# A change to a kernel

A Trainium2 kernel in Tile for eight cores. Each change is traced through the code before it is run; then its result is given, and at the end why.

## The inputs

From the reference program:

~~~python
kernel_name = 'mk_prb_d1_jaxref_r4_aa847f'
_drawn_inputs = setup_float32
def setup_float32(seed: int=0):
    np.random.seed(seed)
    _w = jnp.asarray
    def _L0_attn_setup():
        import jax, jax.numpy as jnp
        import numpy as np
        import math
        THETA = 500.0
        SCALE = 1.0
        NUM_HEADS = 16
        def apply_rope(t, theta=THETA, scale=SCALE):
            D = t.shape[-1]
            L = t.shape[-2]
            half = D // 2
            freqs = 1.0 / theta ** (jnp.arange(half, dtype=jnp.float32) / half)
            angles = scale * jnp.arange(L, dtype=jnp.float32)[:, None] * freqs[None, :]
            cos = jnp.cos(angles)
            sin = jnp.sin(angles)
            t1, t2 = (t[..., :half], t[..., half:])
            return jnp.concatenate([t1 * cos - t2 * sin, t1 * sin + t2 * cos], axis=-1)
        key = jax.random.key(0)
        k1, k2, k3 = jax.random.split(key, 3)
        B, L, Dm = (2, 1024, 256)
        x = jax.random.normal(k1, (B, L, Dm), dtype=jnp.float32)
        w_qkv = jax.random.normal(k2, (Dm, 3 * Dm), dtype=jnp.float32) * (1.0 / math.sqrt(Dm))
        b_qkv = jnp.zeros((3 * Dm,), dtype=jnp.float32)
        w_out = jax.random.normal(k3, (Dm, Dm), dtype=jnp.float32) * (1.0 / math.sqrt(Dm))
        b_out = jnp.zeros((Dm,), dtype=jnp.float32)
        return {'x': x, 'w_qkv': w_qkv, 'b_qkv': b_qkv, 'w_out': w_out, 'b_out': b_out}
    _L0_attn_in = _L0_attn_setup()
    def _L0_ffn_setup():
        import jax, jax.numpy as jnp
        import numpy as np
        B, S, D, T = (4, 1024, 256, 8)
        key = jax.random.key(0)
        k1, k2, k3, k4 = jax.random.split(key, 4)
        x = jax.random.normal(k1, (B, S, D), dtype=jnp.float32)
        tile_sigs = jax.random.normal(k2, (T, D), dtype=jnp.float32)
        bound = 1.0 / np.sqrt(D)
        W = jax.random.uniform(k3, (T, D, D), minval=-bound, maxval=bound, dtype=jnp.float32)
        b = jax.random.uniform(k4, (T, D), minval=-bound, maxval=bound, dtype=jnp.float32)
        return {'x': x, 'tile_sigs': tile_sigs, 'W': W, 'b': b}
    _L0_ffn_in = _L0_ffn_setup()
    _d = {'L0_attn_x': _L0_attn_in['x'], 'L0_attn_w_qkv': _L0_attn_in['w_qkv'], 'L0_attn_b_qkv': _L0_attn_in['b_qkv'], 'L0_attn_w_out': _L0_attn_in['w_out'], 'L0_attn_b_out': _L0_attn_in['b_out'], 'L0_ffn_tile_sigs': _L0_ffn_in['tile_sigs'], 'L0_ffn_W': _L0_ffn_in['W'], 'L0_ffn_b': _L0_ffn_in['b']}
    _x0 = _d['L0_attn_x']
    _d['L0_attn_x'] = jax.random.normal(jax.random.fold_in(jax.random.key(0), 1), (2, 2048, 256), dtype=_x0.dtype)
    del _x0
    return _d
def setup_float32(seed=0):
    import zlib
    import numpy as np
    out = dict(_drawn_inputs(seed))
    spreads = {'L0_attn_b_qkv': (0.0, 0.1), 'L0_attn_b_out': (0.0, 0.1)}
    factors = {}
    for name, (base, spread) in spreads.items():
        noise = np.random.default_rng([zlib.crc32(name.encode()), seed]).standard_normal(out[name].shape)
        drawn = base * np.exp(spread * noise) if base else spread * noise
        out[name] = jnp.asarray(drawn.astype(out[name].dtype))
    for name, factor in factors.items():
        out[name] = (out[name] * factor).astype(out[name].dtype)
    return out
def setup_inputs():
    return {k: jnp.asarray(v).astype(jnp.bfloat16) for k, v in setup_float32(0).items()}
~~~

## The kernel

This version passes the check below.

~~~python
import numpy as np
import ml_dtypes
from contextlib import ExitStack
import concourse.bass as bass
import concourse.tile as tile
from concourse import mybir
from concourse.replica_groups import get_cc_xor_peer_info
dt = mybir.dt
A = mybir.AluOpType
AF = mybir.ActivationFunctionType
BF = dt.bfloat16
F32 = dt.float32
PSUM = bass.MemoryType.PSUM
ET = mybir.EngineType
L = 2048
D = 256
H = 16
NCH = 4
QB = 256
NQB = 2
def input_shard_spec():
    return {"L0_attn_x": ("core_a", None, None)}
def _rope_table():
    half = 8
    freqs = (1.0 / np.float32(500.0) ** (np.arange(half, dtype=np.float32) / np.float32(half))).astype(np.float32)
    ang = (np.arange(L, dtype=np.float32)[:, None] * freqs[None, :]).astype(np.float32)
    cos, sin = np.cos(ang), np.sin(ang)
    i = np.arange(128) % 8
    blk = (np.arange(128) % 32) // 8
    tab = np.empty((NCH, 128, 512), np.float32)
    for g in range(NCH):
        tok = np.concatenate([g * 512 + 4 * np.arange(128) + j for j in range(4)])
        c, s = cos[tok].T[i], sin[tok].T[i]
        b = blk[:, None]
        tab[g] = np.where(b < 2, c, np.where(b == 2, s, -s))
    return tab.astype(ml_dtypes.bfloat16)
def _rope_sum():
    m = np.zeros((128, 128), np.float32)
    for s in range(4):
        for i in range(8):
            for ob, ibs in ((0, (0, 3)), (1, (1, 2)), (2, (1, 2)), (3, (0, 3))):
                for ib in ibs:
                    m[32 * s + 8 * ib + i, 32 * s + 8 * ob + i] = 1.0
    return m.astype(ml_dtypes.bfloat16)
def kernel(tc, ins, outs):
    nc = tc.nc
    x = ins["L0_attn_x"][0]
    wqkv = ins["L0_attn_w_qkv"]
    bqkv = ins["L0_attn_b_qkv"]
    wout = ins["L0_attn_w_out"]
    bout = ins["L0_attn_b_out"]
    sigs = ins["L0_ffn_tile_sigs"]
    W = ins["L0_ffn_W"]
    fb = ins["L0_ffn_b"]
    out = outs[0]
    tk_d = nc.inline_tensor(_rope_table(), name="ropetab")
    cm = np.zeros((128, 384), np.float32)
    cm[:, 0:128] = np.eye(128)
    cm = cm.astype(ml_dtypes.bfloat16)
    even = (np.arange(128) // 32) % 2 == 0
    cm[:, 128:256] = _rope_sum() * even
    cm[:, 256:384] = _rope_sum() * ~even
    cm_d = nc.inline_tensor(cm, name="cmats")
    im = np.zeros((128, 16), np.float32)
    im[:, 0:8] = np.arange(8)
    im[:, 10] = 1e-5
    iota_d = nc.inline_tensor(im, name="iota8")
    with ExitStack() as es:
        cp = es.enter_context(tc.tile_pool(name="const", bufs=1))
        wk = es.enter_context(tc.tile_pool(name="work", bufs=2))
        pp = es.enter_context(tc.tile_pool(name="pbuf", bufs=7))
        ps = es.enter_context(tc.tile_pool(name="ps", bufs=2, space=PSUM))
        pa = es.enter_context(tc.tile_pool(name="pa", bufs=2, space=PSUM))
        pacc = es.enter_context(tc.tile_pool(name="pacc", bufs=1, space=PSUM))
        def aux(shape=(128, 512), dtype=F32):
            return pa.tile(list(shape), dtype, name="aux", tag="aux")
        es.enter_context(tc.manual_schedule(engines={ET.PE, ET.DVE, ET.Pool, ET.Activation}))
        pid = nc.sync.partition_id()
        xs = [cp.tile([128, 4, D], BF, name=f"xs{g}") for g in range(NCH)]
        tk = [cp.tile([128, 512], BF, name=f"tk{g}") for g in range(NCH)]
        chunk = [(pid + g) % 4 for g in range(NCH)]
        def load_x(g):
            nc.sync.dma_start(out=xs[g][:], in_=x[bass.ds(chunk[g] * 512, 512), :].rearrange("(p j) d -> p j d", j=4))
        def load_tk(g):
            nc.sync.dma_start(out=tk[g][:], in_=tk_d[bass.ds(chunk[g], 1), :, :][0])
        cmt = cp.tile([128, 384], BF, name="cmt")
        ident = cmt[:, 0:128]
        rsum = [cmt[:, 128:256], cmt[:, 256:384]]
        wq_s = cp.tile([128, 2, 768], BF, name="wq_s")
        bq1 = cp.tile([1, 768], BF, name="bq1")
        im_s = cp.tile([128, 16], F32, name="im_s")
        iota = im_s[:, 0:8]
        load_x(0)
        nc.scalar.dma_start(out=wq_s[:, :, 0:512], in_=wqkv[:, 0:512].rearrange("(c p) n -> p c n", p=128))
        nc.scalar.dma_start(out=bq1[:], in_=bqkv[:].unsqueeze(0))
        nc.scalar.dma_start(out=im_s[:], in_=iota_d[:, :])
        nc.scalar.dma_start(out=cmt[:], in_=cm_d[:, :])
        load_tk(0)
        nc.sync.dma_start(out=wq_s[:, :, 512:768], in_=wqkv[:, 512:768].rearrange("(c p) n -> p c n", p=128))
        warm = cp.tile([128, 512], BF, name="warm")
        nc.vector.memset(warm[:], 1.0)
        ones = cp.tile([128, 128], BF, name="ones_s")
        nc.vector.memset(ones[:], 1.0)
        mhalf = cp.tile([128, 4], F32, name="mhalf")
        nc.gpsimd.memset(mhalf[:], -0.5)
        for g in range(1, NCH):
            load_x(g)
            load_tk(g)
        sg_s = cp.tile([8, D], BF, name="sg_s")
        nc.sync.dma_start(out=sg_s[:], in_=sigs[:, :])
        wo = cp.tile([128, 2, D], BF, name="wo")
        nc.sync.dma_start(out=wo[:], in_=wout[:, :].rearrange("(c p) n -> p c n", p=128))
        w2 = cp.tile([128, 2, 8, D], BF, name="w2")
        for c in range(2):
            nc.sync.dma_start(out=w2[:, c], in_=W[:, c * 128:(c + 1) * 128, :].rearrange("t p e -> p t e"))
        fb9 = cp.tile([128, D], BF, name="fb9")
        ohx = cp.tile([128, 4, 128], BF, name="ohx")
        ohT = cp.tile([128, 4, 128], BF, name="ohT")
        bo1 = cp.tile([1, D], BF, name="bo1")
        vt = [cp.tile([128, 4, H, 32], BF, name=f"vt{g}") for g in range(NCH)]
        kT = [cp.tile([128, 4, 512], BF, name=f"kT{g}") for g in range(NCH)]
        qz = [cp.tile([128, 2, 512], BF, name=f"qz{c}") for c in range(4)]
        xnT = [cp.tile([128, 2, 512], BF, name=f"xnT{g}") for g in range(NCH)]
        mv0 = cp.tile([128, 4, 2], F32, name="mv0")
        bcol = cp.tile([128, 8], F32, name="bcol")
        wE = cp.tile([128, 2, 2, H, 2, 16], BF, name="wE")
        bE = cp.tile([1, 2, H, 2, 16], BF, name="bE")
        def dup_view(t, off):
            return t[:, off:off + 256].rearrange("p (h i) -> p h i", h=H).unsqueeze(2).to_broadcast([t.shape[0], H, 2, 16])
        for w in range(2):
            nc.gpsimd.tensor_copy(bE[:, w], dup_view(bq1, 256 * w))
        wEf = wE[:].rearrange("p c w h a i -> p c w (h a i)")
        bEf = bE[:].rearrange("p w h a i -> p w (h a i)")
        xnb = [cp.tile([128, 4, D], BF, name=f"xnb{g}") for g in range(NCH)]
        def ln_stats(g, js, mv):
            st = wk.tile([128, 4, 6], F32, name="st")
            for j in js:
                nc.vector.bn_stats(st[:, j], xs[g][:, j])
            for j in js:
                nc.vector.bn_aggr(mv[:, j], st[:, j])
        def ln_pool(g, js, mv):
            a, b = js[0], js[-1] + 1
            n = b - a
            ve = wk.tile([128, 4], F32, name="ve")
            nc.gpsimd.tensor_scalar(ve[:, 0:n], mv[:, a:b, 1], 1.0, 1e-5, A.mult, A.add)
            rstd = wk.tile([128, 4], F32, name="rstd")
            nc.gpsimd.tensor_tensor(rstd[:, 0:n], ve[:, 0:n], mhalf[:, 0:n], A.pow)
            nm = wk.tile([128, 4], F32, name="nm")
            nc.gpsimd.tensor_tensor(nm[:, 0:n], mv[:, a:b, 0], rstd[:, 0:n], A.mult)
            nc.gpsimd.tensor_scalar(nm[:, 0:n], nm[:, 0:n], -1.0, 0.0, A.mult, A.add)
            for i, j in enumerate(js):
                nc.gpsimd.tensor_scalar(xnb[g][:, j], xs[g][:, j], rstd[:, i:i + 1], nm[:, i:i + 1], A.mult, A.add)
        mvg = {g: cp.tile([128, 4, 2], F32, name=f"mvg{g}") for g in range(1, NCH)}
        def ln_steps(g):
            out = [lambda j=j: ln_stats(g, (j,), mvg[g]) for j in range(4)]
            out.append(lambda: (ln_pool(g, range(4), mvg[g]), vones(g)))
            return out
        def transp(dst, src, js):
            n = len(js)
            tp = aux((128, 2, n, 128), BF)
            for c in range(2):
                for i, j in enumerate(js):
                    nc.tensor.transpose(tp[:, c, i], src[:, j, c * 128:(c + 1) * 128], ident)
            nc.vector.tensor_copy(dst[:, :, js[0] * 128:(js[-1] + 1) * 128], tp[:].rearrange("p c j t -> p c (j t)"))
        def proj_k(g, c, t0=0, t1=512):
            kp = aux((128, t1 - t0))
            for dc in range(2):
                nc.tensor.matmul(kp[:], wEf[:, dc, 1, 128 * c:128 * (c + 1)], xnT[g][:, dc, t0:t1], start=dc == 0, stop=dc == 1)
            nc.vector.scalar_tensor_tensor(kT[g][:, c, t0:t1], kp[:], bcol[:, 4 + c:5 + c], tk[g][:, t0:t1], A.add, A.mult)
        qub = {}
        def proj_q(c, b):
            t0, t1 = b * QB, (b + 1) * QB
            qp = aux((128, QB))
            for dc in range(2):
                nc.tensor.matmul(qp[:], wEf[:, dc, 0, 128 * c:128 * (c + 1)], xnT[0][:, dc, t0:t1], start=dc == 0, stop=dc == 1)
            qub[c] = wk.tile([128, QB], BF, name="qu")
            nc.vector.scalar_tensor_tensor(qub[c][:], qp[:], bcol[:, c:c + 1], tk[0][:, t0:t1], A.add, A.mult)
        def rope_q(c, b, fast=False):
            t0, t1 = b * QB, (b + 1) * QB
            q2 = aux((128, 2, QB))
            for u in range(2):
                nc.tensor.matmul(q2[:, u], rsum[u], qub[c][:], start=True, stop=True)
            if fast:
                nc.vector.tensor_copy(qz[c][:, 0, t0:t1], q2[:, 0])
                nc.scalar.copy(qz[c][:, 1, t0:t1], q2[:, 1])
            else:
                nc.vector.tensor_copy(qz[c][:, :, t0:t1], q2[:])
        def proj_v(g, jp):
            vp = aux((128, 2, 256))
            for jj in range(2):
                j = 2 * jp + jj
                for dc in range(2):
                    nc.tensor.matmul(vp[:, jj], xnT[g][:, dc, j * 128:(j + 1) * 128], wq_s[:, dc, 512:768], start=dc == 0, stop=dc == 1)
            nc.vector.tensor_copy(vt[g][:, 2 * jp:2 * jp + 2, :, 0:16], vp[:].rearrange("p j (h i) -> p j h i", h=H))
        def vones(g):
            nc.gpsimd.memset(vt[g][:, :, :, 16:32], 1.0)
        def bias_cols():
            bp = aux((128, 8))
            for w in range(2):
                for c in range(4):
                    nc.tensor.matmul(bp[:, 4 * w + c:4 * w + c + 1], bEf[:, w, 128 * c:128 * (c + 1)], ones[0:1, 0:1], start=True, stop=True)
            nc.vector.tensor_copy(bcol[:], bp[:])
        base = cp.tile([128, 4, D], F32, name="base")
        oh = cp.tile([128, 4, 8], F32, name="oh")
        sT = cp.tile([128, 2, 8], BF, name="sT")
        xT = cp.tile([128, 2, 512], BF, name="xT")
        nmean = cp.tile([128, 4], F32, name="nmean")
        ssum = cp.tile([128, 8], F32, name="ssum")
        sgn = cp.tile([8, D], BF, name="sgn")
        sgl = cp.tile([8, D], BF, name="sgl")
        def ffn_init():
            nc.gpsimd.memset(fb9[:], 0.0)
            nc.gpsimd.memset(ohx[:], 0.0)
            nc.gpsimd.memset(ohx[:, :, 0:1], 1.0)
            nc.sync.dma_start(out=fb9[1:9, :], in_=fb[:, :])
            nc.sync.dma_start(out=bo1[:], in_=bout[:].unsqueeze(0))
            nc.vector.tensor_scalar(sgn[:], sg_s[:], 0.0, None, A.is_gt)
            nc.vector.tensor_scalar(sgl[:], sg_s[:], 0.0, None, A.is_lt)
            nc.vector.tensor_tensor(sgn[:], sgn[:], sgl[:], A.subtract)
        def ffn_sign():
            sp = aux((128, 2, 8), BF)
            for c in range(2):
                nc.tensor.transpose(sp[:, c], sgn[:, c * 128:(c + 1) * 128], ident[0:8, 0:8])
            nc.vector.tensor_copy(sT[:], sp[:])
        def ffn_route():
            rp = aux((128, 5, 8))
            for c in range(2):
                nc.tensor.matmul(rp[:, 4], ones[:], sT[:, c], start=c == 0, stop=c == 1)
            for j in range(4):
                for c in range(2):
                    nc.tensor.matmul(rp[:, j], xT[:, c, j * 128:(j + 1) * 128], sT[:, c], start=c == 0, stop=c == 1)
            nc.vector.tensor_copy(ssum[:], rp[:, 4])
            nc.vector.tensor_scalar(nmean[:], mv0[:, :, 0], -1.0, None, A.mult)
            sc = wk.tile([128, 4, 8], F32, name="sc")
            m8 = wk.tile([128, 4, 8], F32, name="m8")
            i8 = wk.tile([128, 4, 8], dt.uint32, name="i8")
            fi = wk.tile([128, 4], F32, name="fi")
            for j in range(4):
                nc.vector.scalar_tensor_tensor(sc[:, j], ssum[:], nmean[:, j:j + 1], rp[:, j], A.mult, A.add)
            for j in range(4):
                nc.vector.max_with_indices(m8[:, j], i8[:, j], sc[:, j])
            nc.vector.tensor_copy(fi[:], i8[:, :, 0])
            for j in range(4):
                nc.vector.tensor_scalar(oh[:, j], iota, fi[:, j:j + 1], None, A.is_equal)
            nc.vector.tensor_copy(ohx[:, :, 1:9], oh[:])
        def ffn_oht():
            op = aux((128, 4, 128), BF)
            for j in range(4):
                nc.tensor.transpose(op[:, j], ohx[:, j], ident)
            nc.vector.tensor_copy(ohT[:], op[:])
        def ffn_part(j, q):
            yp = aux((128, 2, 256))
            for dc in range(2):
                nc.tensor.matmul(yp[:], xnT[0][:, dc, j * 128:(j + 1) * 128], w2[:, dc, 2 * q:2 * q + 2], start=dc == 0, stop=dc == 1)
            for u in range(2):
                t = 2 * q + u
                prev = xs[0][:, j] if t == 0 else base[:, j]
                nc.vector.scalar_tensor_tensor(base[:, j], yp[:, u], oh[:, j, t:t + 1], prev, A.mult, A.add)
        bvc = cp.tile([128, 2], BF, name="bvc")
        def out_bias_a():
            bvp = aux((128, 2))
            for c in range(2):
                nc.tensor.matmul(bvp[:, c:c + 1], bq1[:, 512 + 128 * c:640 + 128 * c], ones[0:1, 0:1], start=True, stop=True)
            nc.vector.tensor_copy(bvc[:], bvp[:])
        def out_bias_b():
            bop = aux((1, 256))
            for c in range(2):
                nc.tensor.matmul(bop[:], bvc[:, c:c + 1], wo[:, c], start=c == 0, stop=c == 1)
            nc.vector.tensor_tensor(fb9[0:1, :], bop[:], bo1[:], A.add)
        def attn_unit(b, g, c, jp, sp):
            sc = ps.tile([128, 1024], F32, name="slot", tag="slot")
            for t in range(2):
                for r in range(2):
                    j = 2 * jp + t
                    nc.tensor.matmul(
                        sc[:, r * 512 + t * 256:r * 512 + (t + 1) * 256],
                        kT[g][64 * r:64 * r + 64, c, j * 128:(j + 1) * 128],
                        qz[c][64 * r:64 * r + 64, sp, b * QB:(b + 1) * QB],
                        start=True, stop=True, tile_position=(64 * r, 0))
            p = pp.tile([128, 1024], BF, name="pexp")
            nc.scalar.activation(p[:], sc[:], AF.Exp, scale=0.25)
            return p
        def attn_pv(acc, p2, b, g, c, jp):
            for t in range(2):
                j = 2 * jp + t
                for s in range(4):
                    u = s // 2
                    nc.tensor.matmul(
                        acc[32 * s:32 * s + 32, c * 256:(c + 1) * 256],
                        vt[g][:, j, 4 * c + s],
                        p2[s % 2][:, u * 512 + t * 256:u * 512 + (t + 1) * 256],
                        start=(g == 0 and jp == 0 and t == 0 and c % 2 == 0),
                        stop=(g == NCH - 1 and jp == 1 and t == 1),
                        tile_position=(0, 32 * s), skip_group_check=True)
        oN = {}
        aSb = {}
        def grab(acc, b, c):
            aSb[b, c] = cp.tile([128, 256], BF, name=f"aS{b}_{c}")
            nc.vector.tensor_copy(aSb[b, c][:], acc[:, c * 256:(c + 1) * 256])
        def norm_c(b, c):
            aS = aSb[b, c]
            tp = aux((128, 2, 128), BF)
            for h in range(2):
                nc.tensor.transpose(tp[:, h], aS[:, h * 128:(h + 1) * 128], ident)
            tv = tp[:].rearrange("p h (s e) -> p h s e", s=4)
            rl = wk.tile([128, 2, 4], F32, name="rl")
            nc.vector.reciprocal(rl[:], tv[:, :, :, 16])
            if c == 0:
                oN[b] = wk.tile([128, 2, 4, 4, 16], BF, name="oN")
            nc.vector.tensor_tensor(oN[b][:, :, c], tv[:, :, :, 0:16], rl[:].unsqueeze(3).to_broadcast([128, 2, 4, 16]), A.mult)
        oT = {}
        def back_t(b, cc):
            tp = aux((128, 2, 128), BF)
            for h in range(2):
                nc.tensor.transpose(tp[:, h], oN[b][:, h, 2 * cc:2 * cc + 2].rearrange("p c s i -> p (c s i)"), ident)
            if cc == 0:
                oT[b] = wk.tile([128, 2, 2, 128], BF, name="oT")
            nc.vector.tensor_copy(oT[b][:, cc], tp[:])
        res = [cp.tile([128, 2, D], BF, name=f"res{b}") for b in range(NQB)]
        recv = [cp.tile([128, 8, 2 * D], BF, name=f"recv{b}") for b in range(NQB)]
        ov = out.rearrange("b l d -> (b l) d").rearrange("(r p j) d -> p r j d", r=8, j=4)
        def out_proj(b):
            op = aux((128, 2, 256))
            for t in range(2):
                for cc in range(2):
                    nc.tensor.matmul(op[:, t], oT[b][:, cc, t], wo[:, cc], start=cc == 0, stop=False)
                nc.tensor.matmul(op[:, t], ohT[:, 2 * b + t], fb9[:], start=False, stop=True)
                nc.vector.tensor_tensor(res[b][:, t], op[:, t], base[:, 2 * b + t], A.add)
        def send(b):
            with tc.collective(replica_groups=[list(range(8))], shared_outs=[recv[b][:]], sems=1, stream=f"s{b}") as cc:
                for arm in tc.SwitchCoreId([ET.Pool, ET.SP]):
                    rank = arm.logical % 8
                    node = arm.node_id_4
                    if rank:
                        peer = get_cc_xor_peer_info(arm.logical, rank, node_id_4=node)
                        cc.remote_dma(recv[b][:, rank], res[b][:].rearrange("p t d -> p (t d)"), remote_sem=cc.sems[0],
                                      pid=peer.peer_pid, routing_id=peer.peer_routing_id, dma_engine_mask=peer.peer_dma_mask)
                    else:
                        cc.wait_entry_barrier(synchronizes=[])
                        nc.sync.dma_start(out=ov[:, 0, 2 * b:2 * b + 2, :], in_=res[b][:])
                        tot = 0
                        for r in range(1, 8):
                            tot += bin(get_cc_xor_peer_info(arm.logical + r, r, node_id_4=node).peer_dma_mask).count("1")
                        cc.wait_inc(cc.sems[0], tot, acquire=[recv[b][:]])
                        nc.sync.dma_start(out=ov[:, 1:8, 2 * b:2 * b + 2, :],
                                          in_=recv[b][:, 1:8].rearrange("p r (t d) -> p r t d", t=2))
        def warm_up(n):
            wp = aux()
            for _ in range(n):
                nc.tensor.matmul(wp[:], warm[:, 0:128], warm[:], start=True, stop=True)
        sd2 = wk.tile([128, 4], F32, name="sd2")
        nc.scalar.activation(sd2[:, 0:1], warm[:, 0:1], AF.Sqrt)
        warm_up(13)
        ln_stats(0, (0, 1), mv0)
        sd = wk.tile([128, 4], F32, name="sd")
        rs0 = wk.tile([128, 4], F32, name="rs0")
        nc.scalar.activation(sd[:, 0:2], mv0[:, 0:2, 1], AF.Sqrt, bias=im_s[:, 10:11])
        ln_stats(0, (2, 3), mv0)
        nc.scalar.activation(sd[:, 2:4], mv0[:, 2:4, 1], AF.Sqrt, bias=im_s[:, 10:11])
        nc.scalar.activation(sd2[:, 2:3], warm[:, 0:1], AF.Exp)
        def norm0(js):
            nc.vector.reciprocal(rs0[:, js[0]:js[-1] + 1], sd[:, js[0]:js[-1] + 1])
            for j in js:
                nc.vector.tensor_scalar(xnb[0][:, j], xs[0][:, j], mv0[:, j, 0:1], rs0[:, j:j + 1], A.subtract, A.mult)
        norm0((0, 1))
        bias_cols()
        for dc in range(2):
            nc.vector.tensor_copy(wE[:, dc, 0], dup_view(wq_s[:, dc], 0))
        transp(xnT[0], xnb[0], (0, 1))
        ln_stats(1, (0,), mvg[1])
        warm_up(1)
        proj_q(0, 0)
        ln_stats(1, (1,), mvg[1])
        for dc in range(2):
            nc.scalar.copy(wE[:, dc, 1], dup_view(wq_s[:, dc], 256))
        warm_up(1)
        rope_q(0, 0, True)
        proj_k(0, 0, 0, 256)
        warm_up(2)
        vones(0)
        steps = []
        steps.append(lambda: (norm0((2, 3)), transp(xnT[0], xnb[0], (2, 3))))
        steps.append(lambda: proj_k(0, 0, 256, 512))
        steps.append(lambda: proj_q(1, 0))
        steps.append(lambda: proj_k(0, 1, 0, 256))
        steps.append(lambda: rope_q(1, 0))
        steps.append(lambda: proj_v(0, 0))
        steps.append(lambda: proj_k(0, 1, 256, 512))
        steps.append(lambda: proj_q(2, 0))
        steps.append(lambda: (proj_v(0, 1), rope_q(2, 0)))
        steps.append(lambda: proj_k(0, 2))
        steps.append(lambda: proj_q(3, 0))
        steps.append(lambda: (rope_q(3, 0), proj_k(0, 3)))
        doubles = [(b, g, c, jp) for b in range(NQB) for g in range(NCH) for c in range(4) for jp in range(2)]
        pend = []
        acc = {}
        def retire(item):
            p2, dd = item
            b, g, c, jp = dd
            if b not in acc:
                acc[b] = pacc.tile([128, 1024], F32, name="acc")
            attn_pv(acc[b], p2, *dd)
            if g == NCH - 1 and jp == 1:
                def fin(b=b, c=c):
                    grab(acc[b], b, c)
                    if b == 1:
                        norm_c(b, c)
                        if c % 2:
                            back_t(b, c // 2)
                        if c == 3:
                            out_proj(b)
                            send(b)
                return fin
            return None
        units = [(n, sp) for n in range(len(doubles)) for sp in range(2)]
        sched = {}
        def at(u, *fs):
            sched.setdefault(u, []).extend(fs)
        for i in range(16):
            for _ in range((1, 3, 2, 2)[i] if i < 4 else 1):
                if steps:
                    at(i, steps.pop(0))
        at(1, ln_steps(1)[2])
        at(3, *ln_steps(1)[3:])
        for g, us in ((2, (6, 8, 10, 12, 12)), (3, (22, 24, 26, 28, 28))):
            for u, f in zip(us, ln_steps(g)):
                at(u, f)
        for g in range(1, NCH):
            u = 16 * (g - 1)
            at(u + (8 if g == 1 else 3), lambda g=g: transp(xnT[g], xnb[g], range(4)))
            at(u + (10 if g == 1 else 5), lambda g=g: proj_k(g, 0))
            at(u + (12 if g == 1 else 7), lambda g=g: proj_v(g, 0))
            at(u + (14 if g == 1 else 9), lambda g=g: proj_k(g, 1))
            at(u + (17 if g == 1 else 11), lambda g=g: proj_v(g, 1))
            at(u + (18 if g == 1 else 13), lambda g=g: proj_k(g, 2))
            at(u + (20 if g == 1 else 15), lambda g=g: proj_k(g, 3))
        at(47, ffn_init)
        at(49, lambda: proj_q(0, 1))
        for cn in range(4):
            at(51 + 2 * cn, lambda c=cn: rope_q(c, 1), (lambda c=cn: proj_q(c + 1, 1)) if cn < 3 else ffn_sign)
        at(59, out_bias_a, lambda: transp(xT, xs[0], range(4)))
        at(61, out_bias_b, ffn_route)
        at(67, ffn_oht)
        post = [lambda c=cn: norm_c(0, c) for cn in range(4)]
        post.insert(2, lambda: back_t(0, 0))
        post.append(lambda: back_t(0, 1))
        for j in range(4):
            for q in range(4):
                post.append(lambda j=j, q=q: ffn_part(j, q))
            if j == 1:
                post.append(lambda: (out_proj(0), send(0)))
        slots = list(range(69, 122, 2))
        for i, f in enumerate(post):
            at(slots[i * (len(slots) - 1) // (len(post) - 1)], f)
        def keep_warm():
            wp = aux()
            nc.tensor.matmul(wp[:], warm[:, 0:128], warm[:], start=True, stop=True)
        cur = None
        for un, (n, sp) in enumerate(units):
            dd = doubles[n]
            b, g, c, jp = dd
            p = attn_unit(b, g, c, jp, sp)
            fin = None
            if sp == 0:
                cur = p
                if len(pend) > 1:
                    fin = retire(pend.pop(0))
            else:
                pend.append(((cur, p), dd))
            if fin:
                fin()
            for f in sched.get(un, ()):
                f()
            if sp == 1 and un not in sched:
                keep_warm()
        while pend:
            fin = retire(pend.pop(0))
            if fin:
                fin()
~~~

## The check

Each version is built for the chip and then run in the instruction-level simulator with its race detector on. The run must end, and the outputs must be finite and agree with the reference within bounds. A version can fail by a data race, a semaphore race, a deadlock, NaN or inf, wrong values, a read of memory that it has not written, or a refusal by the build. The simulator fills memory that was never written with NaN and refuses most reads of bytes that still belong to an earlier tile. Tile gives a tile its slot at its first write; tiles of one tag take their slots in the order in which the code first writes them, while other ready work may be reordered; a deadlock over slots is found when the kernel is built.

## Change 1, to the kernel above

~~~diff
--- before.py
+++ after.py
@@ -17,6 +17,7 @@
 H = 16
 NCH = 4
 QB = 256
+SAFE = 57600.0
 NQB = 2
 def input_shard_spec():
     return {"L0_attn_x": ("core_a", None, None)}
@@ -54,15 +55,17 @@
     fb = ins["L0_ffn_b"]
     out = outs[0]
     tk_d = nc.inline_tensor(_rope_table(), name="ropetab")
-    cm = np.zeros((128, 384), np.float32)
+    cm = np.zeros((128, 416), np.float32)
     cm[:, 0:128] = np.eye(128)
     cm = cm.astype(ml_dtypes.bfloat16)
     even = (np.arange(128) // 32) % 2 == 0
     cm[:, 128:256] = _rope_sum() * even
     cm[:, 256:384] = _rope_sum() * ~even
+    cm[:, 384:416] = (np.arange(128)[:, None] // 32) == (np.arange(32)[None, :] % 4)
     cm_d = nc.inline_tensor(cm, name="cmats")
     im = np.zeros((128, 16), np.float32)
     im[:, 0:8] = np.arange(8)
+    im[:, 8] = np.arange(128) % 32 >= 16
     im[:, 10] = 1e-5
     iota_d = nc.inline_tensor(im, name="iota8")
     with ExitStack() as es:
@@ -83,9 +86,10 @@
             nc.sync.dma_start(out=xs[g][:], in_=x[bass.ds(chunk[g] * 512, 512), :].rearrange("(p j) d -> p j d", j=4))
         def load_tk(g):
             nc.sync.dma_start(out=tk[g][:], in_=tk_d[bass.ds(chunk[g], 1), :, :][0])
-        cmt = cp.tile([128, 384], BF, name="cmt")
+        cmt = cp.tile([128, 416], BF, name="cmt")
         ident = cmt[:, 0:128]
         rsum = [cmt[:, 128:256], cmt[:, 256:384]]
+        bones = cmt[:, 384:416]
         wq_s = cp.tile([128, 2, 768], BF, name="wq_s")
         bq1 = cp.tile([1, 768], BF, name="bq1")
         im_s = cp.tile([128, 16], F32, name="im_s")
@@ -173,13 +177,13 @@
             qp = aux((128, QB))
             for dc in range(2):
                 nc.tensor.matmul(qp[:], wEf[:, dc, 0, 128 * c:128 * (c + 1)], xnT[0][:, dc, t0:t1], start=dc == 0, stop=dc == 1)
-            qub[c] = wk.tile([128, QB], BF, name="qu")
-            nc.vector.scalar_tensor_tensor(qub[c][:], qp[:], bcol[:, c:c + 1], tk[0][:, t0:t1], A.add, A.mult)
+            qub[c, b] = cp.tile([128, QB], BF, name=f"qu{c}_{b}")
+            nc.vector.scalar_tensor_tensor(qub[c, b][:], qp[:], bcol[:, c:c + 1], tk[0][:, t0:t1], A.add, A.mult)
         def rope_q(c, b, fast=False):
             t0, t1 = b * QB, (b + 1) * QB
             q2 = aux((128, 2, QB))
             for u in range(2):
-                nc.tensor.matmul(q2[:, u], rsum[u], qub[c][:], start=True, stop=True)
+                nc.tensor.matmul(q2[:, u], rsum[u], qub[c, b][:], start=True, stop=True)
             if fast:
                 nc.vector.tensor_copy(qz[c][:, 0, t0:t1], q2[:, 0])
                 nc.scalar.copy(qz[c][:, 1, t0:t1], q2[:, 1])
@@ -319,13 +323,91 @@
         res = [cp.tile([128, 2, D], BF, name=f"res{b}") for b in range(NQB)]
         recv = [cp.tile([128, 8, 2 * D], BF, name=f"recv{b}") for b in range(NQB)]
         ov = out.rearrange("b l d -> (b l) d").rearrange("(r p j) d -> p r j d", r=8, j=4)
-        def out_proj(b):
-            op = aux((128, 2, 256))
+        opt = {}
+        def out_pre(b):
             for t in range(2):
+                opt[b, t] = aux((128, 256))
+                nc.tensor.matmul(opt[b, t][:], ohT[:, 2 * b + t], fb9[:], start=True, stop=False)
                 for cc in range(2):
-                    nc.tensor.matmul(op[:, t], oT[b][:, cc, t], wo[:, cc], start=cc == 0, stop=False)
-                nc.tensor.matmul(op[:, t], ohT[:, 2 * b + t], fb9[:], start=False, stop=True)
-                nc.vector.tensor_tensor(res[b][:, t], op[:, t], base[:, 2 * b + t], A.add)
+                    nc.tensor.matmul(opt[b, t][:], fbT[b][:, cc, t], wo[:, cc], start=False, stop=False)
+                nc.tensor.matmul(opt[b, t][:], oT[b][:, 0, t], wo[:, 0], start=False, stop=False)
+        def out_fin(b):
+            for t in range(2):
+                nc.tensor.matmul(opt[b, t][:], oT[b][:, 1, t], wo[:, 1], start=False, stop=True)
+                nc.vector.tensor_tensor(res[b][:, t], opt[b, t][:], base[:, 2 * b + t], A.add)
+        fbT = [cp.tile([128, 2, 2, 128], BF, name=f"fbT{b}") for b in range(NQB)]
+        sq = [cp.tile([128, 4, 512], BF, name=f"sq{g}") for g in range(NCH + 1)]
+        nrm = cp.tile([128, NCH + 1], F32, name="nrm")
+        kmx = cp.tile([128, 1], F32, name="kmx")
+        okc = cp.tile([128, 1], BF, name="okc")
+        cnt = cp.tile([1, 1], dt.int32, name="cnt")
+        def square_k(g):
+            for c in range(4):
+                nc.gpsimd.tensor_tensor(sq[g][:, c], kT[g][:, c], kT[g][:, c], A.mult)
+        def square_q(b):
+            for c in range(4):
+                nc.gpsimd.tensor_tensor(sq[NCH][:, c, b * QB:(b + 1) * QB], qub[c, b][:], qub[c, b][:], A.mult)
+        def bound(i):
+            bp = aux()
+            for c in range(4):
+                nc.tensor.matmul(bp[32 * c:32 * c + 32, :], bones, sq[i][:, c], start=True, stop=True,
+                                 tile_position=(0, 32 * c), skip_group_check=True)
+            nc.vector.reduce_max(nrm[:, i:i + 1], bp[:], axis=mybir.AxisListType.X)
+        def bound_ok():
+            nc.vector.reduce_max(kmx[:], nrm[:, 0:NCH], axis=mybir.AxisListType.X)
+            nc.vector.tensor_scalar(okc[:], nrm[:, NCH:NCH + 1], kmx[:], SAFE, A.mult, A.is_le)
+        def bound_count():
+            fp = aux((1, 1))
+            nc.tensor.matmul(fp[:], okc[:], ones[:, 0:1], start=True, stop=True)
+            nc.vector.tensor_copy(cnt[:], fp[:])
+        def true_max_path(live_p, live_acc):
+            for b in range(NQB):
+                for h in range(2):
+                    q0 = b * QB + h * 128
+                    fbN = wk.tile([128, 4, 4, 16], BF, name="fbN")
+                    for c in range(4):
+                        for s in range(4):
+                            r, u = s // 2, s % 2
+                            sl = [ps.tile([128, 1024], F32, name="slot", tag="slot") for _ in range(2)]
+                            m2 = wk.tile([128, 2], F32, name="m2")
+                            for g in range(NCH):
+                                nc.tensor.matmul(sl[g // 2][:, (g % 2) * 512:(g % 2 + 1) * 512],
+                                                 qz[c][64 * r:64 * r + 64, u, q0:q0 + 128],
+                                                 kT[g][64 * r:64 * r + 64, c, :],
+                                                 start=True, stop=True, tile_position=(64 * r, 0))
+                            for i in range(2):
+                                nc.vector.reduce_max(m2[:, i:i + 1], sl[i][:], axis=mybir.AxisListType.X)
+                            nm = wk.tile([128, 1], F32, name="nmx")
+                            nc.vector.reduce_max(nm[:], m2[:], axis=mybir.AxisListType.X)
+                            nc.vector.tensor_scalar(nm[:], nm[:], -0.25, None, A.mult)
+                            pT = wk.tile([128, 16, 128], BF, name="pT")
+                            for i in range(2):
+                                pe = wk.tile([128, 8, 128], BF, name="pe")
+                                nc.scalar.activation(pe[:].rearrange("p k t -> p (k t)"), sl[i][:], AF.Exp, bias=nm[:], scale=0.25)
+                                tp = aux((128, 8, 128), BF)
+                                for k in range(8):
+                                    nc.tensor.transpose(tp[:, k], pe[:, k], ident)
+                                nc.vector.tensor_copy(pT[:, 8 * i:8 * i + 8], tp[:])
+                            ov_ = aux((128, 32))
+                            for i in range(16):
+                                nc.tensor.matmul(ov_[:], pT[:, i], vt[i // 4][:, i % 4, 4 * c + s], start=i == 0, stop=i == 15)
+                            rl = wk.tile([128, 1], F32, name="rlf")
+                            nc.vector.reciprocal(rl[:], ov_[:, 16:17])
+                            nc.vector.tensor_scalar(fbN[:, c, s], ov_[:, 0:16], rl[:], None, A.mult)
+                    tp = aux((128, 2, 128), BF)
+                    for cc in range(2):
+                        nc.tensor.transpose(tp[:, cc], fbN[:, 2 * cc:2 * cc + 2].rearrange("p c s i -> p (c s i)"), ident)
+                    nc.vector.tensor_copy(fbT[b][:, :, h], tp[:])
+            for c in range(4):
+                nc.vector.memset(qz[c][:], 0.0)
+                nc.vector.tensor_scalar(aSb[0, c][:], warm[:, 0:256], im_s[:, 8:9], None, A.mult)
+            for g in range(NCH):
+                nc.vector.memset(vt[g][:, :, :, 0:16], 0.0)
+            for p in live_p:
+                nc.vector.memset(p[:], 1.0)
+            if live_acc is not None:
+                for hf in range(2):
+                    nc.vector.tensor_scalar(live_acc[:, hf * 512:(hf + 1) * 512], warm[:], im_s[:, 8:9], None, A.mult)
         def send(b):
             with tc.collective(replica_groups=[list(range(8))], shared_outs=[recv[b][:]], sems=1, stream=f"s{b}") as cc:
                 for arm in tc.SwitchCoreId([ET.Pool, ET.SP]):
@@ -403,13 +485,11 @@
             if g == NCH - 1 and jp == 1:
                 def fin(b=b, c=c):
                     grab(acc[b], b, c)
-                    if b == 1:
+                    if b == 1 and c == 3:
                         norm_c(b, c)
-                        if c % 2:
-                            back_t(b, c // 2)
-                        if c == 3:
-                            out_proj(b)
-                            send(b)
+                        back_t(b, 1)
+                        out_fin(b)
+                        send(b)
                 return fin
             return None
         units = [(n, sp) for n in range(len(doubles)) for sp in range(2)]
@@ -448,10 +528,28 @@
             for q in range(4):
                 post.append(lambda j=j, q=q: ffn_part(j, q))
             if j == 1:
-                post.append(lambda: (out_proj(0), send(0)))
-        slots = list(range(69, 122, 2))
+                post.append(lambda: out_pre(0))
+                post.append(lambda: (out_fin(0), send(0)))
+        slots = list(range(71, 118, 2))
         for i, f in enumerate(post):
             at(slots[i * (len(slots) - 1) // (len(post) - 1)], f)
+        at(119, lambda: norm_c(1, 0))
+        at(123, lambda: norm_c(1, 1))
+        at(125, lambda: back_t(1, 0))
+        at(127, lambda: norm_c(1, 2), lambda: out_pre(1))
+        at(16, lambda: square_k(0))
+        at(24, lambda: bound(0))
+        at(30, lambda: square_k(1))
+        at(36, lambda: bound(1))
+        at(40, lambda: square_k(2))
+        at(46, lambda: square_q(0))
+        at(48, lambda: bound(2))
+        at(50, lambda: square_k(3))
+        at(58, lambda: square_q(1))
+        at(58, lambda: bound(3))
+        at(62, lambda: bound(4), bound_ok)
+        at(65, bound_count)
+        at(0, lambda: [nc.gpsimd.memset(t[:], 0.0) for t in fbT])
         def keep_warm():
             wp = aux()
             nc.tensor.matmul(wp[:], warm[:, 0:128], warm[:], start=True, stop=True)
@@ -473,6 +571,10 @@
                 f()
             if sp == 1 and un not in sched:
                 keep_warm()
+            if un == 69:
+                rv = nc.values_load(cnt[0:1, 0:1], engines=[ET.PE, ET.DVE, ET.Activation], min_val=0, max_val=128)
+                with tc.If(rv < 128):
+                    true_max_path([t for pr, _ in pend for t in pr], acc.get(1))
         while pend:
             fin = retire(pend.pop(0))
             if fin:
~~~

### Trace

1. Inventory, in diff order.
 - `SAFE`; `cm` and `cmt` widen from 384 to 416 columns (`bones`); `im` gains column 8.
 - `proj_q`/`rope_q`: `qu` moves from the rotating work pool to eight `qu{c}_{b}` const tiles.
 - `out_proj` splits into `out_pre` and `out_fin`. These use two `aux` tiles per b (PSUM pool `pa`, tag `aux`), kept in `opt`, plus a new operand `fbT`.
 - New tiles `fbT`, `sq`, `nrm`, `kmx`, `okc`, `cnt`; new helpers `square_k`, `square_q`, `bound`, `bound_ok`, `bound_count`, and `true_max_path`, which uses the `slot` and `aux` tags and writes `aSb`, `qz`, `vt`, the live p tiles and `acc`.
 - `fin` for b=1: only c=3 does work, namely `norm_c`, `back_t(1, 1)`, `out_fin`, `send`.
 - The schedule: `post` gains an entry, `slots` becomes `range(71, 118, 2)`, and there are new `at` entries from 0 to 127.
 - The main loop: at un 69 a `values_load` and a `tc.If`.

2. Constants. `cm` is bf16 by the time column block 384:416 is assigned; the right side is (128,1) against (1,32), giving (128,32). The DMA of `cmt` takes all 416 columns on both sides. Column 8 of `im` is written before `inline_tensor`. Closed: `cm_d` and `iota_d` are made after both writes.

3. SBUF space. New per-partition bytes: `sq` 5 × 4096 = 20480, `qu` 8 × 512 = 4096, `fbT` 2048, `pT` 2 × 4096, `pe` 2 × 2048, `fbN` 2 × 512, small change besides: about 40 KiB. The older large tiles (`vt` 16 KiB, `kT` 16 KiB, `recv` 16 KiB, `pexp` 14 KiB, `xs`, `w2`, `qz`, `xnT`, `xnb` 8 KiB each, the rest smaller) come to about 140 KiB. The Trainium skill's SBUF page gives about 208 KiB usable. There is ample margin.

4. PSUM space. `slot` tiles are 4 KiB: 2 × 2 banks = 4. `aux` is at most 2 KiB: `pa` has `bufs=2`, hence 2 banks. `acc` takes 2 banks. The sum is 8, the count the Trainium skill's PSUM page states. No pool is enlarged, so `aux` stays at two slots. In the path, `tp` of shape (128, 8, 128) bf16 is 2048 bytes, one bank.

5. The bound chain. Does any read precede its write? `sq[0]` is squared at 16 and read at 24; `kT[0]` is finished by the steps at the first units. `sq[1]`: `proj_k(1, 3)` is at 20, square at 30, read at 36. `sq[2]`: `proj_k(2, 3)` at 31, square 40. `sq[3]`: `proj_k(3, 3)` at 47, square 50, read 58. `qub[c, 1]` has its last entry at 55 and is squared at 58; `qub[c, 0]` is squared at 46. `bound(4)` at 62 reads all 512 columns, both halves written. `nrm` has five columns written before `bound_ok`. The GpSimd operands are all SBUF; the PSUM operand is read by `nc.vector.reduce_max`. Nothing here is unwritten.

6. The `If` at un 69. Is `aSb[0, c]` created by then? Retirement at the sp=0 unit of double n takes n−2; double 31 (b=0, c=3, jp=1) is retired at n=33, un 66, so `grab(acc[0], 0, 3)` is done. `acc[1]` is created when double 32 is retired at un 68. `pend` at 69 holds doubles 33 and 34, four written p tiles. The `slot` pair inside is used up per head by `reduce_max` and `Exp`, and no `opt` is alive yet, so the two `aux` slots rotate. `vt`, `kT`, `qz` were written far earlier. `fbT` is memset at unit 0, before either branch. No fault from this order.

7. `post` timing. Length: 4 `norm_c` + 2 `back_t` + 16 `ffn_part` + 2 = 24. `slots` = 71, 73, ..., 117, also 24, so index i maps to slots[i]. The pair sits at indices 14 and 15: `out_pre(0)` at 99 and `out_fin(0)` at 101.

8. Does anything write an `aux` tile between 99 and 101, while `opt[0, 0]` and `opt[0, 1]` fill both slots? Unit 100 has sp=0, so `keep_warm` is skipped, and no `at(100)` exists. The retirement there is of double 48 (jp=0), with no `fin`. `attn_unit` uses `slot`, not `aux`. For b=0 the pair is released by `out_fin(0)` before the next `aux` write. That suspicion closes.

9. The same question for b=1. `at(127, lambda: norm_c(1, 2), lambda: out_pre(1))`. Unit 126 is n=63, sp=0, and retires double 61 (c=2, jp=1), so `grab(acc[1], 1, 2)` precedes `norm_c(1, 2)`. `norm_c(1, 2)` takes an `aux` tile and frees it after its DVE reads. Then `out_pre(1)` executes `opt[b, t] = aux((128, 256))` for t=0 and t=1, each first written by its `ohT` matmul. Both `aux` slots are now held, each accumulation open with `stop=False`.

10. What comes after un 127? `pend` holds doubles 62 and 63. Double 62 has jp=0 and returns None. Double 63 (b=1, g=3, c=3, jp=1) returns `fin`, whose body is `grab`, then, with `b == 1 and c == 3`, `norm_c(1, 3)`. That opens with `tp = aux((128, 2, 128), BF)` and transposes into it: a third `aux` tile.

11. Who frees a slot for it? `opt[1, 0]` has its last accesses in `out_fin(1)`: the matmul `opt[b, t][:], oT[b][:, 1, t]` and the DVE add. That matmul needs `oT[1][:, 1]`, written by `back_t(1, 1)`, which transposes `oN[1]` columns c=2 and 3, and c=3 is written by `norm_c(1, 3)` from that very `tp`. So `tp` waits for a release behind `out_fin(1)`, which waits for `tp`. `back_t(1, 1)` wants an `aux` slot as well.

12. Can reordering escape it? First writes of one tag go in code order, so `tp` cannot take a slot ahead of `opt[1, 0]` and `opt[1, 1]`; and `out_fin` cannot go early, by data. The old `out_proj` allocated its single `aux` after `back_t`, so no such hold existed. The cycle stands regardless of the data or of the `If`.

13. Remaining place: `live_acc` written by DVE. The Trainium skill's PSUM page says VectorE writes leave the has_written bits alone, and double 32's PV matmuls, c=0, set bits only in the first 256 columns; the later c=2 start clears its own bank. This matters only if the branch is taken, and only after a build that would succeed.

14. Ranking: the slot cycle on `aux` at the tail of b=1 is certain on every schedule and is met when the kernel is built, ahead of any value question. The forecast is a deadlock over the two `aux` slots between `out_pre(1)` and `norm_c(1, 3)`.

Verdict before the run: it deadlocks (chance of passing: 4 in 100).

### Result

The version deadlocked.

~~~text
concourse.bass_interp.DeadlockException: Deadlock detected!
Tile aux_6720 (needed by I-6721, InstMatmult from kernel.py::308) is waiting for a slot of tag 'aux' (without tag= or offset=, a tile's tag is its name) of pool 'pa' (bufs=2); all of that tag's slots are held by aux_6692, aux_6697.
If the tiles on a line above must be live at the same time, raise bufs= for their tag or give some of them another tag.
Core 0, ins I-6722, InstMatmult from kernel.py::308 deadlocked waiting for instruction I-6721, InstMatmult from kernel.py::308 to start in instruction I-6722
Core 0, ins I-6724, InstReciprocal from kernel.py::311 deadlocked waiting for instruction I-6721, InstMatmult from kernel.py::308 to complete in instruction I-6724
Core 0, ins I-6724, InstReciprocal from kernel.py::311 deadlocked waiting for instruction I-6722, InstMatmult from kernel.py::308 to complete in instruction I-6724
Core 0, ins I-6725, InstTensorTensor from kernel.py::314 deadlocked waiting for instruction I-6721, InstMatmult from kernel.py::308 to complete in instruction I-6725
Core 0, ins I-6725, InstTensorTensor from kernel.py::314 deadlocked waiting for instruction I-6724, InstReciprocal from kernel.py::311 to complete in instruction I-6725
Core 0, ins I-6725, InstTensorTensor from kernel.py::314 deadlocked waiting for instruction I-6722, InstMatmult from kernel.py::308 to complete in instruction I-6725
Core 0, ins I-6727, InstMatmult from kernel.py::319 deadlocked waiting for instruction I-6725, InstTensorTensor from kernel.py::314 to complete in instruction I-6727
Core 0, ins I-6727, InstMatmult from kernel.py::319 deadlocked waiting for instruction I-6721, InstMatmult from kernel.py::308 to start in instruction I-6727
Core 0, ins I-6727, InstMatmult from kernel.py::319 deadlocked waiting for instruction I-6722, InstMatmult from kernel.py::308 to start in instruction I-6727
Core 0, ins I-6728, InstMatmult from kernel.py::319 deadlocked waiting for instru
~~~

## Trying a fix

Steps 9 to 12 found it: `aux_6720` is the `tp` of `norm_c(1, 3)`, and `aux_6692` and `aux_6697` are `opt[1, 0]` and `opt[1, 1]`. The early sums need other PSUM; `slot` has no later user after unit 127. For b=0, `aux` already suffices (step 8).

~~~diff
--- before.py
+++ after.py
@@ -327,5 +327,5 @@
         def out_pre(b):
             for t in range(2):
-                opt[b, t] = aux((128, 256))
+                opt[b, t] = ps.tile([128, 256], F32, name="slot", tag="slot") if b else aux((128, 256))
                 nc.tensor.matmul(opt[b, t][:], ohT[:, 2 * b + t], fb9[:], start=True, stop=False)
                 for cc in range(2):
~~~

Both `aux` slots stay free for `norm_c(1, 3)` and `back_t(1, 1)`. The two `slot` tiles need only the `Exp` calls of units 126 and 127, which wait for nothing in the tail. The smaller tiles add no bank, and each sum keeps a bank of its own. What remains is a fault the deadlock hid, in the `If` or the values; the traced order gives no sign of one, so a pass is likely. Chance of passing: 84 in 100.

The patched version passed the check.

The pass confirms that moving b=1's two sums to `slot` removes the cycle; the patched version was not run on a chip. The patch cures the fault and keeps the early `out_pre(1)` at unit 127. The sums, queued ahead of double 62's PV matmuls, now wait for the `Exp` of units 126 and 127. Calling `out_pre(1)` after `back_t(1, 1)` would also mend it, but would lose the early start.

## Why change 1 failed

Live tiles of a tag cannot exceed its bufs. The message states this rule, and first writes of one tag go in code order, so a later tile cannot pass the two open sums. Before the change, `out_proj` asked for its single `aux` tile only after `back_t` and finished with it in the same call, so no sum stayed open across `norm_c` or `back_t`.

On a chip. The build stops while the instructions are being ordered, so no program exists and nothing reaches a chip.

The trace in hindsight. Steps 9 to 12 decided it, and they hold. Step 1 is loose where it says that for b=1 "only c=3 does work": `grab` still runs for every c, as step 9 itself uses. The pass of the patched version shows that the kernel fits and that its outputs agree, but the space sum of step 3 stays an estimate, not added in bytes. The printed results do not show whether the `tc.If` branch was taken, so they do not settle the `live_acc` write of step 13, which the patched version keeps.

To carry over. When a change splits an accumulation so that its PSUM tiles stay open across other work, take each tile of that tag first written before the closing matmul, the drain loop after the last scheduled unit included, and count it with the tiles of the tag that cannot be released before it is used. No such count may exceed the tag's bufs; tiles released one after another share a slot.
